# A change to a kernel

A Trainium2 kernel in raw Bass. Each change is traced through the code before it is run; then its result is given, and at the end why.

## The inputs

The reference program's inputs, by name, type and shape:

~~~text
L0_attn_x: float32 [16, 1024, 256]
L0_attn_W_ret: float32 [256, 256]
L0_attn_b_ret: float32 [256]
L0_attn_ln1_scale: float32 [256]
L0_attn_ln1_bias: float32 [256]
L0_attn_W1: float32 [256, 1024]
L0_attn_b1: float32 [1024]
L0_attn_W2: float32 [1024, 256]
L0_attn_b2: float32 [256]
L0_attn_ln2_scale: float32 [256]
L0_attn_ln2_bias: float32 [256]
L0_ffn_W_fc: float32 [1024, 256]
L0_ffn_ln_w: float32 [1024]
L0_ffn_ln_b: float32 [1024]
L0_ffn_W_proj: float32 [256, 1024]
~~~

## The kernel

This version passes the check below.

~~~python
from contextlib import ExitStack
import concourse.bass as bass
from concourse import mybir
F32 = mybir.dt.float32
F16 = mybir.dt.float16
U32 = mybir.dt.uint32
ALU = mybir.AluOpType
ACT = mybir.ActivationFunctionType
AX_X = mybir.AxisListType.X
P = 128
H = 256
F = 1024
KC = H // P
FC = F // P
TILES = 4
TOK = TILES * P
HALF = 512
NG = 4
LAG = 2
LAG2 = 3
EARLY1 = 1
EARLY = 2
SQ = 3
NORM_SCALE = 2.0 ** 10
PART_SCALE = 2.0 ** 14
GATE_SCALE = 2.0 ** 6
EPS = 1e-5
class Step:
    def __init__(self, pair, offset):
        self.pair, self.offset = pair, offset
    def shift(self, n):
        return Step(self.pair, self.offset + n)
    @property
    def parity(self):
        return self.offset % 2
    def value(self, per, n):
        return self.pair * (2 * per) + (self.offset * per + n)
def preln_retention_ffn_ternary_kernel(nc, x, W_ret, b_ret, ln1_scale, ln1_bias, W1, b1, W2, b2,
                                       ln2_scale, ln2_bias, W_fc, ln_w, ln_b, W_proj, out):
    B, S, _ = x.shape
    BLOCKS = B * S // TOK
    assert S == 2 * TOK and BLOCKS % 2 == 0
    x_flat = x.rearrange("b s d -> (b s) d")
    out_flat = out.rearrange("b s d -> (b s) d")
    with ExitStack() as ctx:
        def sb(name, shape, dt=F32):
            return ctx.enter_context(nc.sbuf_tensor(name, shape, dt))
        def sem(name):
            return ctx.enter_context(nc.semaphore(name))
        wret_hi, wret_lo = sb("wret_hi", [P, KC, H], F16), sb("wret_lo", [P, KC, H], F16)
        w1_hi, w1_lo = sb("w1_hi", [P, KC, F], F16), sb("w1_lo", [P, KC, F], F16)
        w2_hi, w2_lo = sb("w2_hi", [P, FC, H], F16), sb("w2_lo", [P, FC, H], F16)
        qfc = sb("qfc", [P, KC, F], F16)
        qproj = sb("qproj", [P, FC, H], F16)
        wret_raw, w1_raw = sb("wret_raw", [P, KC, H]), sb("w1_raw", [P, KC, F])
        wfc_raw, wproj_raw = sb("wfc_raw", [P, FC, H]), sb("wproj_raw", [P, KC, F])
        bret_col, s1_col, bias1_col = sb("bret_col", [P, KC]), sb("s1_col", [P, KC]), sb("bias1_col", [P, KC])
        b1_col, lnw_col, lnb_col = sb("b1_col", [P, FC]), sb("lnw_col", [P, FC]), sb("lnb_col", [P, FC])
        s1_row, hbias_row, b2_row = sb("s1_row", [P, H]), sb("hbias_row", [P, H]), sb("b2_row", [P, H])
        s2_row, bias2_row = sb("s2_row", [P, H]), sb("bias2_row", [P, H])
        cs_row, bp_row = sb("cs_row", [P, H]), sb("bp_row", [P, H])
        gate_col = sb("gate_col", [P, FC])
        ident, ones = sb("ident", [P, P]), sb("ones", [P, P])
        halves = sb("halves", [P, TOK])
        expo = sb("expo", [P, TILES])
        abs_sum = sb("abs_sum", [P, 2])
        thr, nthr = sb("thr", [P, 2]), sb("nthr", [P, 2])
        peak, peak_all = sb("peak", [P, 5]), sb("peak_all", [P, 5])
        pow2, ipow2 = sb("pow2", [P, 5]), sb("ipow2", [P, 5])
        part_inv = sb("part_inv", [P, 5])
        w1_peak, w1_inv = sb("w1_peak", [P, KC]), sb("w1_inv", [P, KC])
        ret_scale, w1_scale, w2_scale, gate_back = (sb(n, [P, 1]) for n in
                                                    ("ret_scale", "w1_scale", "w2_scale", "gate_back"))
        x_in, x_bias = sb("x_in", [P, 2, TILES, H]), sb("x_bias", [P, 2, TILES, H])
        x0, hs, xhat = sb("x0", [P, TILES, H]), sb("hs", [P, TILES, H]), sb("xhat", [P, TILES, H])
        h_res = sb("h_res", [P, 2, TILES, H])
        z = sb("z", [P, TILES, H])
        x1, x2 = sb("x1", [P, 2, TILES, H]), sb("x2", [P, TILES, H])
        g2 = sb("g2", [P, FC, TOK])
        square = sb("square", [P, SQ, TOK])
        g_sum = sb("g_sum", [P, 2, TOK])
        y = sb("y", [P, 2, TILES, H])
        x0T_hi, x0T_lo = sb("x0T_hi", [P, KC, TOK], F16), sb("x0T_lo", [P, KC, TOK], F16)
        xhT_hi, xhT_lo = sb("xhT_hi", [P, KC, TOK], F16), sb("xhT_lo", [P, KC, TOK], F16)
        x2T_hi, x2T_lo = sb("x2T_hi", [P, KC, TOK], F16), sb("x2T_lo", [P, KC, TOK], F16)
        tanh, ret = sb("tanh", [P, KC, TOK]), sb("ret", [P, 2, KC, TOK])
        g1T_hi, g1T_lo = sb("g1T_hi", [P, FC, TOK], F16), sb("g1T_lo", [P, FC, TOK], F16)
        g2T_hi, g2T_lo = sb("g2T_hi", [P, FC, TOK], F16), sb("g2T_lo", [P, FC, TOK], F16)
        def over(buffer, pattern, **sizes):
            return buffer[:].rearrange(pattern, **sizes)
        scratch = [g2[:, 4 * n:4 * n + 4].rearrange("p c n -> p (c n)") for n in range(2)]
        qproj_f = over(y, "p s t n -> p (s t) n")
        w2_raw = over(x1, "p s t n -> p (s t) n")
        lhs_bc = [buffer[:].bitcast(F32).rearrange("p c (e n) -> p (c e) n", n=P)[:, 0:FC] for buffer in (g2T_hi, g2T_lo)]
        LN = ("x", "h", "z", "1")
        bn = {n: sb(f"bn_{n}", [P, TILES, 6]) for n in LN}
        mv = {n: sb(f"mv_{n}", [P, TILES, 2]) for n in LN}
        neg_mean = {n: sb(f"neg_mean_{n}", [P, TILES]) for n in LN}
        var_eps = {n: sb(f"var_eps_{n}", [P, TILES]) for n in LN + ("g",)}
        rstd = {n: sb(f"rstd_{n}", [P, TILES]) for n in LN + ("g",)}
        g_back = sb("g_back", [P, TILES])
        neg_mean_g, mean_sq, mean2 = (sb(n, [P, TILES]) for n in ("neg_mean_g", "mean_sq", "mean2"))
        acc = [ctx.enter_context(nc.psum_tensor(f"acc{j}", [P, 2, H], F32)) for j in range(2)]
        ring = [ctx.enter_context(nc.psum_tensor(f"ring{j}", [P, HALF], F32)) for j in range(NG)]
        front = [ctx.enter_context(nc.psum_tensor(f"front{j}", [P, HALF], F32)) for j in range(2)]
        w_loaded, q_loaded, v_loaded = sem("w_loaded"), sem("q_loaded"), sem("v_loaded")
        pool_setup, dve_setup, act_setup, pe_setup = (sem(n) for n in
                                                      ("pool_setup", "dve_setup", "act_setup", "pe_setup"))
        x_loaded, y_stored = [sem("x_loaded0"), sem("x_loaded1")], [sem("y_stored0"), sem("y_stored1")]
        bn_done = {n: sem(f"bn_done_{n}") for n in LN}
        mv_done = {n: sem(f"mv_done_{n}") for n in LN}
        st_ready = {n: sem(f"st_ready_{n}") for n in LN + ("g",)}
        rs_done = {n: sem(f"rs_done_{n}") for n in LN + ("g",)}
        x0_ready, xbias_ready = sem("x0_ready"), sem("xbias_ready")
        x0_transposed, x0_hi, x0_lo = sem("x0_transposed"), sem("x0_hi"), sem("x0_lo")
        gates_ready, tanh_ready, scan_ready = sem("gates_ready"), sem("tanh_ready"), sem("scan_ready")
        ret_back, hs_ready = sem("ret_back"), sem("hs_ready")
        xhat_ready, hmul_done, hres_ready = sem("xhat_ready"), sem("hmul_done"), sem("hres_ready")
        xh_transposed, xh_hi, xh_lo = sem("xh_transposed"), sem("xh_hi"), sem("xh_lo")
        up1, gelu1, g1_hi, g1_lo = sem("up1"), sem("gelu1"), sem("g1_hi"), sem("g1_lo")
        down1, z_ready = sem("down1"), sem("z_ready")
        zn_done, zmul_done, x1_ready = sem("zn_done"), sem("zmul_done"), sem("x1_ready")
        x2_ready, x1b_ready, gback_ready = sem("x2_ready"), sem("x1b_ready"), sem("gback_ready")
        x2_transposed, x2_hi, x2_lo = sem("x2_transposed"), sem("x2_hi"), sem("x2_lo")
        up2, gelu2 = sem("up2"), sem("gelu2")
        g2_hi, g2_lo, squared = sem("g2_hi"), sem("g2_lo"), sem("squared")
        g_added, sq_added = sem("g_added"), sem("sq_added")
        g_totals, g_means, g_diff = sem("g_totals"), sem("g_means"), sem("g_diff")
        down2, centred, y_ready = sem("down2"), sem("centred"), sem("y_ready")
        block = ctx.enter_context(nc.Block())
        def steps(engine, step, first, between=None):
            for k in range(-2, first):
                if k == 1 and between:
                    between()
                step(Step(0, k))
            last = BLOCKS - 2
            with engine.Fori(0, (last - first) // 2) as pair:
                step(Step(pair, first), middle=True)
                step(Step(pair, first + 1), middle=True)
            for k in range(last, BLOCKS + 2):
                step(Step(0, k))
        def wait_alone(engine, past, past_value, semaphore, value):
            if not isinstance(value, int):
                engine.compute_val(value)
            engine.wait_ge(past, past_value)
            engine.wait_ge(semaphore, value)
        def runs(k, middle, shift):
            return middle or 0 <= k.offset + shift < BLOCKS
        def add_chunk(engine, b, n, c, src, slots, done, added):
            engine.wait_ge(done, b.value(FC, c + 1))
            if c > 1:
                engine.wait_ge(added, b.value(FC - 1, c - 1))
            engine.tensor_tensor(g_sum[:, n], src[:, 0] if c == 1 else g_sum[:, n], src[:, c % slots], ALU.add)\
                .then_inc(added, 1)
        def half_pairs(b):
            return b.pair + b.offset // 2
        @block.sync
        def _(sp):
            def load(k):
                sp.dma_start(x_in[:, k.parity], x_flat[bass.ts(k.value(1, 0), TOK), :]
                             .rearrange("(t p) d -> p t d", p=P)).then_inc(x_loaded[k.parity], 16)
            load(Step(0, 0))
            for dst, src in ((w1_raw, W1), (w2_raw, W2), (wret_raw, W_ret)):
                sp.dma_start(dst[:], src.rearrange("(c p) d -> p c d", p=P)).then_inc(w_loaded, 16)
            load(Step(0, 1))
            for dst, src in ((wfc_raw, W_fc), (wproj_raw, W_proj)):
                sp.dma_start(dst[:], src.rearrange("(c p) d -> p c d", p=P)).then_inc(q_loaded, 16)
            def step(k, middle=False):
                if runs(k, middle, 3) and runs(k, middle, 1):
                    sp.wait_ge(xbias_ready, k.shift(1).value(1, 1))
                    load(k.shift(3))
                if runs(k, middle, -2):
                    b = k.shift(-2)
                    sp.wait_ge(y_ready, b.value(1, 1))
                    sp.dma_start(out_flat[bass.ts(b.value(1, 0), TOK), :].rearrange("(t p) d -> p t d", p=P),
                                 y[:, b.parity]).then_inc(y_stored[b.parity], 16)
            for k in range(-1, 3):
                step(Step(0, k))
            with sp.Fori(0, (BLOCKS - 3 - 3) // 2) as pair:
                step(Step(pair, 3), middle=True)
                step(Step(pair, 4), middle=True)
            for k in range(BLOCKS - 3, BLOCKS + 2):
                step(Step(0, k))
            for s in y_stored:
                sp.wait_ge(s, 16 * BLOCKS // 2)
        @block.gpsimd
        def _(pool):
            pool.memset(ident[:], 0.0).then_inc(pool_setup, 1)
            pool.memset(ones[:], 1.0).then_inc(pool_setup, 1)
            pool.memset(halves[:], 0.5).then_inc(pool_setup, 1)
            pool.memset(expo[:], -0.5).then_inc(pool_setup, 1)
            pool.wait_ge(pool_setup, 4)
            pool.affine_select(out=ident[:], in_=ident[:], compare_op=ALU.not_equal, fill=1.0,
                               base=0, pattern=[[-1, P]], channel_multiplier=1).then_inc(pool_setup, 1)
            pool.wait_ge(dve_setup, PEAKS)
            pool.partition_all_reduce(peak_all[:], peak[:], P, bass.bass_isa.ReduceOp.max)\
                .then_inc(pool_setup, 1)
            pool.wait_ge(dve_setup, SCALES)
            def inverse_root(n, b):
                pool.wait_ge(st_ready[n], b.value(1, 1))
                pool.tensor_tensor(rstd[n][:], var_eps[n][:], expo[:], ALU.pow).then_inc(rs_done[n], 1)
                wait_alone(pool, pool_setup, 6, rs_done[n], b.value(1, 1))
            def normalise(dst, src, n, done):
                for t in range(TILES):
                    last = pool.tensor_scalar(dst[:, t], src[:, t], neg_mean[n][:, t:t + 1],
                                              rstd[n][:, t:t + 1], ALU.add, ALU.mult)
                last.then_inc(done, 1)
            def over_tiles(row):
                return row[:, None, :].to_broadcast([P, TILES, H])
            def step(k, middle=False):
                if runs(k, middle, -2):
                    b = k.shift(-2)
                    inverse_root("g", b)
                    pool.tensor_scalar(g_back[:], rstd["g"][:], gate_back[:, 0:1], None, ALU.mult)\
                        .then_inc(gback_ready, 1)
                if runs(k, middle, -1):
                    b = k.shift(-1)
                    inverse_root("1", b)
                    normalise(x2, x1[:, b.parity], "1", x2_ready)
                    pool.wait_ge(x2_ready, b.value(1, 1))
                    if not middle and b.offset == 0:
                        pool.wait_ge(dve_setup, SETUP_END)
                    pool.tensor_tensor(x1[:, b.parity], x1[:, b.parity], over_tiles(bp_row), ALU.add)\
                        .then_inc(x1b_ready, 1)
                if runs(k, middle, 1):
                    b = k.shift(1)
                    if not middle and b.offset == 0:
                        pool.wait_ge(x_loaded[0], 16)
                    pool.tensor_tensor(x_bias[:, b.parity], x_in[:, b.parity], over_tiles(bias2_row), ALU.add)\
                        .then_inc(xbias_ready, 1)
                    inverse_root("h", b)
                    normalise(xhat, hs, "h", xhat_ready)
                    pool.wait_ge(xhat_ready, b.value(1, 1))
                    pool.tensor_tensor(h_res[:, b.parity], xhat[:], over_tiles(s1_row), ALU.mult)\
                        .then_inc(hmul_done, 1)
                    pool.wait_ge(hmul_done, b.value(1, 1))
                    pool.tensor_tensor(h_res[:, b.parity], h_res[:, b.parity], over_tiles(hbias_row), ALU.add)\
                        .then_inc(hres_ready, 1)
                if runs(k, middle, 2):
                    b = k.shift(2)
                    inverse_root("x", b)
                    normalise(x0, x_in[:, b.parity], "x", x0_ready)
                if runs(k, middle, -1):
                    for c in range(1, FC):
                        add_chunk(pool, k.shift(-1), 1, c, square, SQ, squared, sq_added)
                if runs(k, middle, 0):
                    inverse_root("z", k)
                    normalise(x1[:, k.parity], z, "z", zn_done)
                    pool.wait_ge(zn_done, k.value(1, 1))
                    pool.tensor_tensor(x1[:, k.parity], x1[:, k.parity], over_tiles(s2_row), ALU.mult)\
                        .then_inc(zmul_done, 1)
                    pool.wait_ge(zmul_done, k.value(1, 1))
                    pool.tensor_tensor(x1[:, k.parity], x1[:, k.parity], x_bias[:, k.parity], ALU.add)\
                        .then_inc(x1_ready, 1)
            steps(pool, step, 2)
        @block.scalar
        def _(act):
            cols = ((s1_col, ln1_scale), (bias1_col, ln1_bias), (b1_col, b1), (lnw_col, ln_w), (lnb_col, ln_b),
                    (bret_col, b_ret))
            rows = ((s1_row, ln1_scale), (hbias_row, ln1_bias), (b2_row, b2), (s2_row, ln2_scale),
                    (bias2_row, ln2_bias))
            for dst, src in cols:
                with nc.allow_non_contiguous_dma("a few hundred elements, once"):
                    act.dma_start(dst[:], src.rearrange("(c p) -> p c", p=P)).then_inc(v_loaded, 16)
            for dst, src in rows:
                act.dma_start(dst[:], src.partition_broadcast(P)).then_inc(v_loaded, 16)
            act.wait_ge(w_loaded, 16 * 3)
            act.wait_ge(dve_setup, SCALES)
            act.activation(wret_hi[:], wret_raw[:], ACT.Copy, scale=part_inv[:, 0:1]).then_inc(act_setup, 1)
            for kc in range(KC):
                act.activation(w1_hi[:, kc], w1_raw[:, kc], ACT.Copy, scale=w1_inv[:, kc:kc + 1])\
                    .then_inc(act_setup, 1)
            act.activation(w2_hi[:], w2_raw, ACT.Copy, scale=part_inv[:, 2:3]).then_inc(act_setup, 1)
            act.wait_ge(q_loaded, 16 * 2)
            for n, raw in enumerate((wfc_raw, wproj_raw)):
                act.activation(scratch[n], raw[:].rearrange("p c d -> p (c d)"), ACT.Abs,
                               accum_out=abs_sum[:, n:n + 1]).then_inc(act_setup, 1)
            def high_parts(b, dst, transposed, done):
                for m in range(KC):
                    act.wait_ge(transposed, b.value(KC, m + 1))
                    act.activation(dst[:, m], front[m][:], ACT.Copy).then_inc(done, 1)
            def gelu_second(b, c):
                act.wait_ge(up2, b.value(FC, c + 1))
                act.activation(g2[:, c], ring[c % NG][:], ACT.Gelu, scale=1.0 / NORM_SCALE).then_inc(gelu2, 1)
            def gelu_and_high(k, c):
                g = ring[c % NG]
                act.wait_ge(up1, k.value(FC, c + 1))
                act.activation(g[:], g[:], ACT.Gelu_apprx_tanh, bias=b1_col[:, c:c + 1],
                               scale=w1_scale[:, 0:1]).then_inc(gelu1, 1)
                act.wait_ge(gelu1, k.value(FC, c + 1))
                act.activation(g1T_hi[:, c], g[:], ACT.Copy, scale=part_inv[:, 4:5]).then_inc(g1_hi, 1)
            def step(k, middle=False):
                for c in range(FC):
                    if runs(k, middle, 0):
                        gelu_and_high(k, c)
                    if c == X0T_AT and runs(k, middle, 1):
                        high_parts(k.shift(1), x0T_hi, x0_transposed, x0_hi)
                    if c == GATES_AT and runs(k, middle, 1):
                        for m in range(KC):
                            act.wait_ge(gates_ready, k.shift(1).value(KC, m + 1))
                            act.activation(tanh[:, m], front[m][:], ACT.Tanh, bias=bret_col[:, m:m + 1],
                                           scale=ret_scale[:, 0:1]).then_inc(tanh_ready, 1)
                    if c == X2T_AT and runs(k, middle, -1):
                        high_parts(k.shift(-1), x2T_hi, x2_transposed, x2_hi)
                if runs(k, middle, -1):
                    gelu_second(k.shift(-1), 0)
                for c in range(FC):
                    if runs(k, middle, -1):
                        b = k.shift(-1)
                        if c + 1 < FC:
                            gelu_second(b, c + 1)
                        act.wait_ge(gelu2, b.value(FC, c + 1))
                        act.activation(g2T_hi[:, c], g2[:, c], ACT.Copy, scale=gate_col[:, c:c + 1])\
                            .then_inc(g2_hi, 1)
                        if c >= SQ:
                            act.wait_ge(sq_added, b.value(FC - 1, max(c - SQ, 1)))
                        act.activation(square[:, c % SQ], g2[:, c], ACT.Square).then_inc(squared, 1)
                    if c == XHAT_AT and runs(k, middle, 1):
                        high_parts(k.shift(1), xhT_hi, xh_transposed, xh_hi)
            steps(act, step, 2)
        @block.vector
        def _(dve):
            count = [0]
            def link(instruction):
                count[0] += 1
                instruction.then_inc(dve_setup, 1)
                dve.wait_ge(dve_setup, count[0])
            def largest(n, src):
                link(dve.tensor_reduce(out=peak[:, n:n + 1], in_=src, axis=AX_X, op=ALU.max,
                                       apply_absolute_value=True))
            dve.wait_ge(v_loaded, 16 * 11)
            dve.wait_ge(w_loaded, 16 * 3)
            link(dve.tensor_reduce(out=w1_peak[:], in_=w1_raw[:], axis=AX_X, op=ALU.max,
                                   apply_absolute_value=True))
            link(dve.tensor_tensor(w1_peak[:], w1_peak[:], s1_col[:], ALU.mult))
            dve.wait_ge(pe_setup, PE_BIAS)
            link(dve.tensor_tensor(b1_col[:], front[0][:, 0:FC], b1_col[:], ALU.add))
            for n, src in enumerate((wret_raw[:].rearrange("p c n -> p (c n)"), w1_peak[:],
                                     w2_raw.rearrange("p c n -> p (c n)"), lnw_col[:], b1_col[:])):
                largest(n, src)
            assert count[0] == PEAKS
            dve.wait_ge(pool_setup, 6)
            link(dve.scalar_tensor_tensor(peak_all[:, 4:5], peak_all[:, 1:2], float(H), peak_all[:, 4:5],
                                          ALU.mult, ALU.add))
            link(dve.tensor_scalar(peak_all[:], peak_all[:], 2.0 ** -60, None, ALU.max))
            link(dve.tensor_single_scalar(pow2[:].bitcast(U32), peak_all[:].bitcast(U32), 0x7F800000,
                                          ALU.bitwise_and))
            link(dve.reciprocal(ipow2[:], pow2[:]))
            link(dve.tensor_scalar(part_inv[:], ipow2[:], PART_SCALE, None, ALU.mult))
            link(dve.tensor_scalar(w1_inv[:], s1_col[:], part_inv[:, 1:2], None, ALU.mult))
            link(dve.tensor_scalar(ret_scale[:], pow2[:, 0:1], 0.5 / (NORM_SCALE * PART_SCALE), None, ALU.mult))
            link(dve.tensor_scalar(w1_scale[:], pow2[:, 1:2], 1.0 / (NORM_SCALE * PART_SCALE), None, ALU.mult))
            link(dve.tensor_scalar(w2_scale[:], pow2[:, 2:3], pow2[:, 4:5], None, ALU.mult))
            link(dve.tensor_scalar(w2_scale[:], w2_scale[:], PART_SCALE ** -2, None, ALU.mult))
            link(dve.tensor_scalar(gate_back[:], pow2[:, 3:4], 1.0 / GATE_SCALE, None, ALU.mult))
            link(dve.tensor_scalar(gate_col[:], lnw_col[:], ipow2[:, 3:4], GATE_SCALE, ALU.mult, ALU.mult))
            link(dve.tensor_scalar(bret_col[:], bret_col[:], 0.5, None, ALU.mult))
            link(dve.tensor_scalar(s1_row[:], s1_row[:], 1.0 / NORM_SCALE, None, ALU.mult))
            link(dve.tensor_tensor(hbias_row[:], hbias_row[:], b2_row[:], ALU.add))
            assert count[0] == SCALES
            dve.wait_ge(act_setup, 1)
            link(dve.scalar_tensor_tensor(wret_lo[:], wret_raw[:], part_inv[:, 0:1], wret_hi[:],
                                          ALU.mult, ALU.subtract))
            for kc in range(KC):
                dve.wait_ge(act_setup, 2 + kc)
                link(dve.scalar_tensor_tensor(w1_lo[:, kc], w1_raw[:, kc], w1_inv[:, kc:kc + 1], w1_hi[:, kc],
                                              ALU.mult, ALU.subtract))
            dve.wait_ge(act_setup, 2 + KC)
            link(dve.scalar_tensor_tensor(w2_lo[:], w2_raw, part_inv[:, 2:3], w2_hi[:], ALU.mult, ALU.subtract))
            assert count[0] == PARTS
            def ternary():
                dve.wait_ge(pe_setup, PE_SUMS)
                link(dve.tensor_scalar(thr[:], ring[0][:, 0:2], 0.5 / (H * F), 0.5e-6, ALU.mult, ALU.add))
                link(dve.tensor_scalar(nthr[:], thr[:], -1.0, None, ALU.mult))
                for n, raw in enumerate((wfc_raw, wproj_raw)):
                    flat = raw[:].rearrange("p c d -> p (c d)")
                    link(dve.tensor_scalar(scratch[n], flat, nthr[:, n:n + 1], None, ALU.is_lt))
                    link(dve.scalar_tensor_tensor(flat, flat, thr[:, n:n + 1], scratch[n],
                                                  ALU.is_gt, ALU.subtract))
                assert count[0] == TERNARY
                for c in range(FC):
                    link(dve.tensor_scalar(lhs_bc[0][:, c], ones[:], gate_col[:, c:c + 1], None, ALU.mult))
                    link(dve.tensor_scalar(lhs_bc[1][:, c], ones[:], lnb_col[:, c:c + 1], None, ALU.mult))
                assert count[0] == TERNARY + 2 * FC
            def ternary_back():
                for n in range(4):
                    dve.wait_ge(pe_setup, PE_SUMS + n + 1)
                    kc, c0 = n // 2, 4 * (n % 2)
                    link(dve.tensor_copy(qfc[:, kc, c0 * P:(c0 + 4) * P], ring[n][:]))
                for n in range(4):
                    dve.wait_ge(pe_setup, PE_SUMS + 4 + n + 1)
                    link(dve.tensor_copy(qproj[:, 2 * n:2 * n + 2].rearrange("p c d -> p (c d)"), ring[n][:]))
                    link(dve.tensor_copy(qproj_f[:, 2 * n:2 * n + 2].rearrange("p c d -> p (c d)"), ring[n][:]))
                assert count[0] == BACK
                dve.wait_ge(pe_setup, PE_ROWS)
                link(dve.tensor_copy(cs_row[:], acc[0][:, 0]))
                link(dve.tensor_copy(bp_row[:], acc[1][:, 0]))
                assert count[0] == SETUP_END
            def statistics(n, b, src, var_scale, eps):
                for t in range(TILES):
                    last = dve.bn_stats(bn[n][:, t], src[:, t])
                last.then_inc(bn_done[n], 1)
                wait_alone(dve, dve_setup, PARTS, bn_done[n], b.value(1, 1))
                for t in range(TILES):
                    last = dve.bn_aggr(mv[n][:, t], bn[n][:, t])
                last.then_inc(mv_done[n], 1)
                dve.wait_ge(mv_done[n], b.value(1, 1))
                dve.tensor_scalar(neg_mean[n][:], mv[n][:, :, 0], -1.0, None, ALU.mult)
                dve.tensor_scalar(var_eps[n][:], mv[n][:, :, 1], var_scale, eps, ALU.mult, ALU.add)\
                    .then_inc(st_ready[n], 1)
            def low_parts(b, dst_hi, dst_lo, hi_done, lo_done):
                for m in range(KC):
                    dve.wait_ge(hi_done, b.value(KC, m + 1))
                    dve.tensor_tensor(dst_lo[:, m], front[m][:], dst_hi[:, m], ALU.subtract).then_inc(lo_done, 1)
            def finish(b, middle):
                dve.wait_ge(g_totals, b.value(1, 1))
                dve.tensor_scalar(neg_mean_g[:], front[0][:, 0:TILES], -1.0 / F, None, ALU.mult).then_inc(g_means, 1)
                dve.tensor_scalar(mean_sq[:], front[0][:, TILES:2 * TILES], 1.0 / F, EPS, ALU.mult, ALU.add)\
                    .then_inc(g_means, 1)
                dve.wait_ge(g_means, b.value(3, 1))
                dve.tensor_tensor(mean2[:], neg_mean_g[:], neg_mean_g[:], ALU.mult).then_inc(g_means, 1)
                dve.wait_ge(g_means, b.value(3, 3))
                dve.tensor_tensor(mean2[:], mean_sq[:], mean2[:], ALU.subtract).then_inc(g_diff, 1)
                dve.wait_ge(g_diff, b.value(1, 1))
                dve.tensor_scalar(var_eps["g"][:], mean2[:], EPS, None, ALU.max).then_inc(st_ready["g"], 1)
                if middle or b.offset >= 2:
                    dve.wait_ge(y_stored[b.parity], half_pairs(b) * 16)
                dve.wait_ge(down2, b.value(1, 1))
                for t in range(TILES):
                    last = dve.scalar_tensor_tensor(y[:, b.parity, t], cs_row[:], neg_mean_g[:, t:t + 1],
                                                    acc[t // 2][:, t % 2], ALU.mult, ALU.add)
                last.then_inc(centred, 1)
            def finish_out(b):
                dve.wait_ge(gback_ready, b.value(1, 1))
                dve.wait_ge(x1b_ready, b.value(1, 1))
                dve.wait_ge(centred, b.value(1, 1))
                for t in range(TILES):
                    last = dve.scalar_tensor_tensor(y[:, b.parity, t], y[:, b.parity, t], g_back[:, t:t + 1],
                                                    x1[:, b.parity, t], ALU.mult, ALU.add)
                last.then_inc(y_ready, 1)
            def step(k, middle=False):
                if runs(k, middle, -2):
                    finish(k.shift(-2), middle)
                for c in range(FC):
                    if runs(k, middle, 0):
                        dve.wait_ge(g1_hi, k.value(FC, c + 1))
                        dve.scalar_tensor_tensor(g1T_lo[:, c], ring[c % NG][:], part_inv[:, 4:5], g1T_hi[:, c],
                                                 ALU.mult, ALU.subtract).then_inc(g1_lo, 1)
                    if c == FINISH_AT and runs(k, middle, -2):
                        finish_out(k.shift(-2))
                    if c == X0T_AT and runs(k, middle, 1):
                        low_parts(k.shift(1), x0T_hi, x0T_lo, x0_hi, x0_lo)
                    if c == GATES_AT and runs(k, middle, 1):
                        b = k.shift(1)
                        for m in range(KC):
                            dve.wait_ge(tanh_ready, b.value(KC, m + 1))
                            first = b.parity == 0
                            dve.tensor_tensor_scan(ret[:, b.parity, m], halves[:], tanh[:, m],
                                                   -2.0 if first else ret[:, 0, m, TOK - 1:TOK],
                                                   ALU.mult, ALU.add).then_inc(scan_ready, 1)
                    if c == STAT1_AT and runs(k, middle, -1):
                        b = k.shift(-1)
                        dve.wait_ge(x1_ready, b.value(1, 1))
                        statistics("1", b, x1[:, b.parity], NORM_SCALE ** -2, EPS * NORM_SCALE ** -2)
                    if c == RET_AT and runs(k, middle, 1):
                        b = k.shift(1)
                        for j in range(2):
                            dve.wait_ge(ret_back, b.value(2, j + 1))
                            dve.scalar_tensor_tensor(hs[:, 2 * j:2 * j + 2].rearrange("p t d -> p (t d)"),
                                                     front[j][:], NORM_SCALE / 4,
                                                     x0[:, 2 * j:2 * j + 2].rearrange("p t d -> p (t d)"),
                                                     ALU.mult, ALU.add).then_inc(hs_ready, 1)
                        dve.wait_ge(hs_ready, b.value(2, 2))
                        statistics("h", b, hs, NORM_SCALE ** -2, EPS)
                    if c == X2T_AT and runs(k, middle, -1):
                        low_parts(k.shift(-1), x2T_hi, x2T_lo, x2_hi, x2_lo)
                    if c == STATX_AT and runs(k, middle, 2):
                        b = k.shift(2)
                        dve.wait_ge(x_loaded[b.parity], half_pairs(b) * 16 + 16)
                        statistics("x", b, x_in[:, b.parity], NORM_SCALE ** -2, EPS * NORM_SCALE ** -2)
                if runs(k, middle, 0):
                    dve.wait_ge(down1, k.value(1, 1))
                    dve.wait_ge(hres_ready, k.value(1, 1))
                    for j in range(2):
                        dve.scalar_tensor_tensor(z[:, 2 * j:2 * j + 2], acc[j][:], w2_scale[:, 0:1],
                                                 h_res[:, k.parity, 2 * j:2 * j + 2], ALU.mult, ALU.add)\
                            .then_inc(z_ready, 1)
                for c in range(FC):
                    if runs(k, middle, -1):
                        b = k.shift(-1)
                        if c > 0:
                            add_chunk(dve, b, 0, c, g2, FC, gelu2, g_added)
                        dve.wait_ge(g2_hi, b.value(FC, c + 1))
                        dve.scalar_tensor_tensor(g2T_lo[:, c], g2[:, c], gate_col[:, c:c + 1],
                                                 g2T_hi[:, c], ALU.mult, ALU.subtract).then_inc(g2_lo, 1)
                    if c == XHAT_AT and runs(k, middle, 1):
                        low_parts(k.shift(1), xhT_hi, xhT_lo, xh_hi, xh_lo)
                    if c == STATZ_AT and runs(k, middle, 0):
                        dve.wait_ge(z_ready, k.value(2, 2))
                        statistics("z", k, z, 1.0, EPS)
                if not middle and k.offset == -1:
                    ternary()
            steps(dve, step, 4, ternary_back)
        @block.tensor
        def _(pe):
            def transposes(src, done):
                for m in range(KC):
                    for t in range(TILES):
                        last = pe.transpose(front[m][:, t * P:(t + 1) * P], src[:, t, m * P:(m + 1) * P], ident[:])
                    last.then_inc(done, 1)
            pe.wait_ge(w_loaded, 16 * 3)
            pe.wait_ge(v_loaded, 16 * 11)
            pe.wait_ge(pool_setup, 5)
            for c in range(FC):
                for kc in range(KC):
                    last = pe.matmul(front[0][:, c:c + 1], w1_raw[:, kc, c * P:(c + 1) * P], bias1_col[:, kc:kc + 1],
                                     start=(kc == 0), stop=(kc == KC - 1))
            last.then_inc(pe_setup, 1)
            pe.wait_ge(act_setup, 2 + KC + 2)
            pe.matmul(ring[0][:, 0:2], ones[:], abs_sum[:], start=True, stop=True).then_inc(pe_setup, 1)
            pe.wait_ge(dve_setup, PARTS)
            def ternary():
                pe.wait_ge(dve_setup, TERNARY)
                for kc in range(KC):
                    for c0 in (0, 4):
                        for c in range(c0, c0 + 4):
                            last = pe.transpose(ring[2 * kc + c0 // 4][:, (c - c0) * P:(c - c0 + 1) * P],
                                                wfc_raw[:, c, kc * P:(kc + 1) * P], ident[:])
                        last.then_inc(pe_setup, 1)
                for n in range(4):
                    pe.wait_ge(dve_setup, TERNARY + 2 * FC + n + 1)
                    for c in (2 * n, 2 * n + 1):
                        for kc in range(KC):
                            last = pe.transpose(ring[n][:, ((c % 2) * KC + kc) * P:((c % 2) * KC + kc + 1) * P],
                                                wproj_raw[:, kc, c * P:(c + 1) * P], ident[:])
                    last.then_inc(pe_setup, 1)
                pe.wait_ge(dve_setup, BACK)
                pe.wait_ge(z_ready, 2)
                for n in range(2):
                    for c in range(FC):
                        last = pe.matmul(acc[n][:, 0], lhs_bc[n][:, c], qproj_f[:, c],
                                         start=(c == 0), stop=(c == FC - 1))
                last.then_inc(pe_setup, 1)
                pe.wait_ge(dve_setup, SETUP_END)
            def products(dst, parts, first=True, last=True, **kw):
                for n, (lhsT, rhs) in enumerate(parts):
                    mm = pe.matmul(dst, lhsT, rhs, start=first and n == 0, stop=last and n == len(parts) - 1, **kw)
                return mm
            def up_first(k, c):
                cols = slice(c * P, (c + 1) * P)
                products(ring[c % NG][:], [
                    p for kc in range(KC) for p in ((w1_hi[:, kc, cols], xhT_hi[:, kc]),
                                                    (w1_hi[:, kc, cols], xhT_lo[:, kc]),
                                                    (w1_lo[:, kc, cols], xhT_hi[:, kc]))]).then_inc(up1, 1)
            def down_first(k, c):
                pe.wait_ge(g1_lo, k.value(FC, c + 1))
                for t in range(TILES):
                    cols = slice(t * P, (t + 1) * P)
                    mm = products(acc[t // 2][:, t % 2], ((g1T_hi[:, c, cols], w2_hi[:, c]),
                                                          (g1T_hi[:, c, cols], w2_lo[:, c]),
                                                          (g1T_lo[:, c, cols], w2_hi[:, c])),
                                  first=c == 0 and t % 2 == 0, last=c == FC - 1, skip_group_check=True)
                if c == FC - 1:
                    mm.then_inc(down1, 1)
            def up_second(b, c):
                if c >= NG:
                    pe.wait_ge(gelu2, b.value(FC, c - NG + 1))
                products(ring[c % NG][:], [
                    (qfc[:, kc, c * P:(c + 1) * P], part[:, kc])
                    for kc in range(KC) for part in (x2T_hi, x2T_lo)]).then_inc(up2, 1)
            def totals(b):
                pe.wait_ge(g_added, b.value(FC - 1, FC - 1))
                pe.wait_ge(sq_added, b.value(FC - 1, FC - 1))
                for n in range(2):
                    for t in range(TILES):
                        last = pe.matmul(front[0][:, n * TILES + t:n * TILES + t + 1], g_sum[:, n, t * P:(t + 1) * P],
                                         ones[:, 0:1], start=n == 0 and t == 0, stop=True, skip_group_check=True)
                last.then_inc(g_totals, 1)
            def down_second(b, c):
                pe.wait_ge(g2_lo, b.value(FC, c + 1))
                for t in range(TILES):
                    cols = slice(t * P, (t + 1) * P)
                    mm = products(acc[t // 2][:, t % 2], ((g2T_hi[:, c, cols], qproj[:, c]),
                                                          (g2T_lo[:, c, cols], qproj[:, c])),
                                  first=c == 0 and t % 2 == 0, last=c == FC - 1, skip_group_check=True)
                if c == FC - 1:
                    mm.then_inc(down2, 1)
            def starts_early(k, middle):
                return middle or k.offset > 1
            def step(k, middle=False):
                if runs(k, middle, 0) and not starts_early(k, middle):
                    pe.wait_ge(xh_lo, k.value(KC, KC))
                if not middle and k.offset == 0:
                    pe.wait_ge(dve_setup, PARTS + 1)
                for c in range(FC + LAG):
                    if c < FC and runs(k, middle, 0) and not (c < EARLY1 and starts_early(k, middle)):
                        up_first(k, c)
                    if c >= LAG and runs(k, middle, 0):
                        if c == LAG and (middle or k.offset >= 2):
                            pe.wait_ge(centred, k.shift(-2).value(1, 1))
                        down_first(k, c - LAG)
                    if c == TOTALS_AT and runs(k, middle, -2):
                        totals(k.shift(-2))
                    if c == X0T_AT and runs(k, middle, 1):
                        if runs(k, middle, -2):
                            pe.wait_ge(g_means, k.shift(-2).value(3, 2))
                        pe.wait_ge(x0_ready, k.shift(1).value(1, 1))
                        transposes(x0, x0_transposed)
                    if c == GATES_AT and runs(k, middle, 1):
                        pe.wait_ge(x0_lo, k.shift(1).value(KC, KC))
                        for m in range(KC):
                            cols = slice(m * P, (m + 1) * P)
                            products(front[m][:], [
                                p for kc in range(KC) for p in ((wret_hi[:, kc, cols], x0T_hi[:, kc]),
                                                                (wret_hi[:, kc, cols], x0T_lo[:, kc]),
                                                                (wret_lo[:, kc, cols], x0T_hi[:, kc]))])\
                                .then_inc(gates_ready, 1)
                    if c == RET_AT and runs(k, middle, 1):
                        b = k.shift(1)
                        pe.wait_ge(scan_ready, b.value(KC, KC))
                        for t in range(TILES):
                            for m in range(KC):
                                mm = pe.transpose(front[t // 2][:, (t % 2) * H + m * P:(t % 2) * H + (m + 1) * P],
                                                  ret[:, b.parity, m, t * P:(t + 1) * P], ident[:])
                            if t % 2:
                                mm.then_inc(ret_back, 1)
                    if c == X2T_AT and runs(k, middle, -1):
                        if runs(k, middle, 1):
                            pe.wait_ge(hs_ready, k.shift(1).value(2, 2))
                        pe.wait_ge(x2_ready, k.shift(-1).value(1, 1))
                        transposes(x2, x2_transposed)
                    ahead = c - (FC + LAG - 1 - EARLY)
                    if 0 <= ahead < EARLY and runs(k, middle, -1):
                        if ahead == 0:
                            pe.wait_ge(x2_lo, k.shift(-1).value(KC, KC))
                        up_second(k.shift(-1), ahead)
                for c in range(EARLY, FC + LAG2):
                    if runs(k, middle, -1):
                        if c < FC:
                            up_second(k.shift(-1), c)
                        if c >= LAG2:
                            if c == LAG2 and runs(k, middle, 0):
                                pe.wait_ge(z_ready, k.value(2, 2))
                            ahead = c - (FC + LAG2 - 1 - EARLY1)
                            if 0 <= ahead < EARLY1 and runs(k, middle, 1) and starts_early(k.shift(1), middle):
                                if ahead == 0:
                                    pe.wait_ge(xh_lo, k.shift(1).value(KC, KC))
                                up_first(k.shift(1), ahead)
                            down_second(k.shift(-1), c - LAG2)
                    if c == XHAT_AT and runs(k, middle, 1):
                        pe.wait_ge(xhat_ready, k.shift(1).value(1, 1))
                        transposes(xhat, xh_transposed)
            steps(pe, step, 2, ternary)
X0T_AT, GATES_AT, STAT1_AT, RET_AT, X2T_AT = 1,3,2,5,6
TOTALS_AT = 1
FINISH_AT, STATX_AT = 3,4
XHAT_AT, STATZ_AT = 2,7
PEAKS = 3 + 5
SCALES = PEAKS + 15
PARTS = SCALES + 2 + KC
TERNARY = PARTS + 6
BACK = TERNARY + 2 * FC + 4 + 8
SETUP_END = BACK + 2
PE_BIAS = 1
PE_SUMS = 2
PE_ROWS = PE_SUMS + 8 + 1
_INS = ["L0_attn_x", "L0_attn_W_ret", "L0_attn_b_ret", "L0_attn_ln1_scale", "L0_attn_ln1_bias", "L0_attn_W1",
        "L0_attn_b1", "L0_attn_W2", "L0_attn_b2", "L0_attn_ln2_scale", "L0_attn_ln2_bias", "L0_ffn_W_fc",
        "L0_ffn_ln_w", "L0_ffn_ln_b", "L0_ffn_W_proj"]
_OUTS = [((16, 1024, 256), "float32")]
def kernel(**inputs):
    import numpy as _np
    import concourse.bacc as _bacc
    from concourse import mybir as _mybir
    from concourse.bass_utils import run_bass_kernel_spmd as _run
    nc = _bacc.Bacc("TRN2", target_bir_lowering=False, num_devices=1)
    arrays, args = {}, []
    for name in _INS:
        a = _np.ascontiguousarray(inputs[name])
        arrays[f"in_{name}_dram"] = a
        args.append(nc.dram_tensor(f"in_{name}_dram", a.shape, _mybir.dt.from_np(a.dtype), kind="ExternalInput").ap())
    for i, (shape, dtype) in enumerate(_OUTS):
        dt = _mybir.dt.from_np(_np.dtype(dtype))
        args.append(nc.dram_tensor(f"out_{i}_dram", shape, dt, kind="ExternalOutput").ap())
    preln_retention_ffn_ternary_kernel(nc, *args)
    r = _run(nc, [arrays], core_ids=[0])
    got = tuple(r.results[0][f"out_{i}_dram"] for i in range(len(_OUTS)))
    return got[0]
~~~

## The check

Each version is built for the chip and then run in the instruction-level simulator with its race detector on. The run must end, and the outputs must be finite and agree with the reference within bounds. A version can fail by a data race, a semaphore race, a deadlock, NaN or inf, wrong values, a read of memory that it has not written, or a refusal by the build. The simulator fills memory that was never written with NaN and refuses most reads of bytes that still belong to an earlier tile.

## Change 1, to the kernel above

~~~diff
--- before.py
+++ after.py
@@ -413,23 +413,25 @@
                     dve.wait_ge(hi_done, b.value(KC, m + 1))
                     dve.tensor_tensor(dst_lo[:, m], front[m][:], dst_hi[:, m], ALU.subtract).then_inc(lo_done, 1)
             def finish(b, middle):
-                dve.wait_ge(g_totals, b.value(1, 1))
-                dve.tensor_scalar(neg_mean_g[:], front[0][:, 0:TILES], -1.0 / F, None, ALU.mult).then_inc(g_means, 1)
-                dve.tensor_scalar(mean_sq[:], front[0][:, TILES:2 * TILES], 1.0 / F, EPS, ALU.mult, ALU.add)\
+                dve.wait_ge(g_totals, b.value(2, 1))
+                dve.tensor_scalar(neg_mean_g[:], front[1][:, 0:TILES], -1.0 / F, None, ALU.mult).then_inc(g_means, 1)
+                dve.wait_ge(g_means, b.value(3, 1))
+                if middle or b.offset >= 2:
+                    dve.wait_ge(y_stored[b.parity], half_pairs(b) * 16)
+                dve.wait_ge(down2, b.value(1, 1))
+                for t in range(TILES):
+                    last = dve.scalar_tensor_tensor(y[:, b.parity, t], cs_row[:], neg_mean_g[:, t:t + 1],
+                                                    acc[t // 2][:, t % 2], ALU.mult, ALU.add)
+                last.then_inc(centred, 1)
+            def variance_g(b):
+                dve.wait_ge(g_totals, b.value(2, 2))
+                dve.tensor_scalar(mean_sq[:], front[1][:, TILES:2 * TILES], 1.0 / F, EPS, ALU.mult, ALU.add)\
                     .then_inc(g_means, 1)
-                dve.wait_ge(g_means, b.value(3, 1))
                 dve.tensor_tensor(mean2[:], neg_mean_g[:], neg_mean_g[:], ALU.mult).then_inc(g_means, 1)
                 dve.wait_ge(g_means, b.value(3, 3))
                 dve.tensor_tensor(mean2[:], mean_sq[:], mean2[:], ALU.subtract).then_inc(g_diff, 1)
                 dve.wait_ge(g_diff, b.value(1, 1))
                 dve.tensor_scalar(var_eps["g"][:], mean2[:], EPS, None, ALU.max).then_inc(st_ready["g"], 1)
-                if middle or b.offset >= 2:
-                    dve.wait_ge(y_stored[b.parity], half_pairs(b) * 16)
-                dve.wait_ge(down2, b.value(1, 1))
-                for t in range(TILES):
-                    last = dve.scalar_tensor_tensor(y[:, b.parity, t], cs_row[:], neg_mean_g[:, t:t + 1],
-                                                    acc[t // 2][:, t % 2], ALU.mult, ALU.add)
-                last.then_inc(centred, 1)
             def finish_out(b):
                 dve.wait_ge(gback_ready, b.value(1, 1))
                 dve.wait_ge(x1b_ready, b.value(1, 1))
@@ -446,6 +448,8 @@
                         dve.wait_ge(g1_hi, k.value(FC, c + 1))
                         dve.scalar_tensor_tensor(g1T_lo[:, c], ring[c % NG][:], part_inv[:, 4:5], g1T_hi[:, c],
                                                  ALU.mult, ALU.subtract).then_inc(g1_lo, 1)
+                    if c == TOTALS_AT[1] - 1 and runs(k, middle, -2):
+                        variance_g(k.shift(-2))
                     if c == FINISH_AT and runs(k, middle, -2):
                         finish_out(k.shift(-2))
                     if c == X0T_AT and runs(k, middle, 1):
@@ -503,8 +507,10 @@
             steps(dve, step, 4, ternary_back)
         @block.tensor
         def _(pe):
-            def transposes(src, done):
+            def transposes(src, done, totals_of=None):
                 for m in range(KC):
+                    if m == 1 and totals_of:
+                        pe.wait_ge(g_means, totals_of.value(3, 2))
                     for t in range(TILES):
                         last = pe.transpose(front[m][:, t * P:(t + 1) * P], src[:, t, m * P:(m + 1) * P], ident[:])
                     last.then_inc(done, 1)
@@ -568,13 +574,11 @@
                 products(ring[c % NG][:], [
                     (qfc[:, kc, c * P:(c + 1) * P], part[:, kc])
                     for kc in range(KC) for part in (x2T_hi, x2T_lo)]).then_inc(up2, 1)
-            def totals(b):
-                pe.wait_ge(g_added, b.value(FC - 1, FC - 1))
-                pe.wait_ge(sq_added, b.value(FC - 1, FC - 1))
-                for n in range(2):
-                    for t in range(TILES):
-                        last = pe.matmul(front[0][:, n * TILES + t:n * TILES + t + 1], g_sum[:, n, t * P:(t + 1) * P],
-                                         ones[:, 0:1], start=n == 0 and t == 0, stop=True, skip_group_check=True)
+            def totals(b, n):
+                pe.wait_ge((g_added, sq_added)[n], b.value(FC - 1, FC - 1))
+                for t in range(TILES):
+                    last = pe.matmul(front[1][:, n * TILES + t:n * TILES + t + 1], g_sum[:, n, t * P:(t + 1) * P],
+                                     ones[:, 0:1], start=n == 0 and t == 0, stop=True, skip_group_check=True)
                 last.then_inc(g_totals, 1)
             def down_second(b, c):
                 pe.wait_ge(g2_lo, b.value(FC, c + 1))
@@ -599,13 +603,11 @@
                         if c == LAG and (middle or k.offset >= 2):
                             pe.wait_ge(centred, k.shift(-2).value(1, 1))
                         down_first(k, c - LAG)
-                    if c == TOTALS_AT and runs(k, middle, -2):
-                        totals(k.shift(-2))
+                    if c in TOTALS_AT and runs(k, middle, -2):
+                        totals(k.shift(-2), TOTALS_AT.index(c))
                     if c == X0T_AT and runs(k, middle, 1):
-                        if runs(k, middle, -2):
-                            pe.wait_ge(g_means, k.shift(-2).value(3, 2))
                         pe.wait_ge(x0_ready, k.shift(1).value(1, 1))
-                        transposes(x0, x0_transposed)
+                        transposes(x0, x0_transposed, k.shift(-2) if runs(k, middle, -2) else None)
                     if c == GATES_AT and runs(k, middle, 1):
                         pe.wait_ge(x0_lo, k.shift(1).value(KC, KC))
                         for m in range(KC):
@@ -651,8 +653,8 @@
                         pe.wait_ge(xhat_ready, k.shift(1).value(1, 1))
                         transposes(xhat, xh_transposed)
             steps(pe, step, 2, ternary)
-X0T_AT, GATES_AT, STAT1_AT, RET_AT, X2T_AT = 1,3,2,5,6
-TOTALS_AT = 1
+X0T_AT, GATES_AT, STAT1_AT, RET_AT, X2T_AT = 2,4,2,6,7
+TOTALS_AT = (0, 1)
 FINISH_AT, STATX_AT = 3,4
 XHAT_AT, STATZ_AT = 2,7
 PEAKS = 3 + 5
~~~

### Trace

1. The hunks in order.
- `finish`: reads sums from `front[1][:, 0:TILES]` after `g_totals` 2b+1, increments `g_means` once, and goes straight to the `y` / `centred` work. The mean-square, difference and `var_eps["g"]` lines move to a new `variance_g`, which waits `g_totals` 2b+2.
- DVE `step`: calls `variance_g` at c == `TOTALS_AT[1] - 1` = 0.
- `transposes`: optional wait on `g_means` before m = 1 (`front[1]`).
- `totals(b, n)`: one half per call, into `front[1]`, with one `g_totals` increment each.
- PE `step`: calls at c in (0, 1); X0T passes the wait into `transposes`.
- Constants: X0T 2, GATES 4, STAT1 2, RET 6, X2T 7.

2. Semaphore values. `value(2, n)` is 4·pair + 2·offset + n, so block b gives 2b+1 and 2b+2. `totals` increments on the last matmul of each half, which yields exactly these. `g_means` still gets three increments per block: neg_mean 3b+1, mean_sq 3b+2, mean2 3b+3, all from DVE in that queue order. PE's `totals_of.value(3, 2)` therefore covers both reads of `front[1]`. `neg_mean_g` is read by the centring and by mean2 after `dve.wait_ge(g_means, b.value(3, 1))`. The counts agree.

3. Does `front[1]` still hold live data when `totals(b, 0)` clears its bits at PE step k, c = 0 (b = k-2)? For k from 2 to 31 the last use is the xhat transposes of step k-1. `pe.wait_ge(xh_lo, k.shift(1).value(KC, KC))` in that step precedes the early `up_first`, and `xh_lo` follows the ScalarE read through `xh_hi`. For k = 32 and 33 the last use is the x2 transposes, and `pe.wait_ge(x2_lo, ...)` closes it.

4. Accumulate flags. Only n == 0, t == 0 has start, which clears the written bits of the bank. Columns 1 to 7 then find clear bits and overwrite. Nothing writes `front[1]` between c = 0 and c = 1: X0T comes after both halves. Columns 4..7 receive plain values in the second call, so the numbers are right if the accesses are ordered.

5. Is the m = 0 x0 transpose into `front[0]` safe without the old wait? Totals no longer live there, and the earlier xhat readers are covered by the `xh_lo` wait of step 3. It is safe. For k = 32, X0T does not run and X2T writes `front[1]`. It waits `x2_ready` 32, which Pool raises after `inverse_root("g", 30)`, which needs `st_ready["g"]`, raised after DVE waited `g_means` 3b+3. That is closed too.

6. Deadlock at a middle step k. DVE `finish` needs the first half (PE c = 0) and `down2` from step k-1. DVE c = 0 needs `g1_hi` of chunk 0, whose `up_first` was issued early. `variance_g` needs PE c = 1, whose only new wait is `sq_added`, raised by Pool in its step k-1. PE c = 2 needs `centred` and `g_means` 3b+2, both by then available. ScalarE at c = 2 has done its chunk 2 before X0T, and `up_first(k, 2)` precedes X0T on PE. There is no cycle here.

7. The shifted positions. GATES at PE c = 4 needs `x0_lo`, produced by DVE at c = 2. RET at c = 6 needs scans from DVE c = 4. X2T at c = 7 needs `hs_ready` from DVE c = 6.
 At PE c = 7 also `ahead` = 7 - 7 = 0, and the transposes stand before `pe.wait_ge(x2_lo, ...)` in that iteration. `x2_lo` comes from DVE c = 7, which needs `up_first(k, 7)`, issued at the top of the same PE iteration.
 `up_second(b, 0)` then overwrites `ring[0]` (chunk 4), whose last DVE read is earlier in the queue than the low parts waited for. The DVE and ScalarE loops run to c = 7, so X2T still executes. This closes.

8. What orders the second half's writes against the DVE read of the first half? PE at c = 0: four matmuls to `front[1][:, 0:4]`, `g_totals` to 2b+1. DVE: `dve.wait_ge(g_totals, b.value(2, 1))`, then `tensor_scalar(neg_mean_g[:], front[1][:, 0:TILES], ...)`. PE at c = 1: `up_first(k, 1)` into `ring[1]` if it runs, with no wait, then `pe.wait_ge((g_added, sq_added)[n], ...)` with n = 1, then four matmuls into `front[1][:, 4:8]`.
 `sq_added` comes from Pool step k-1, which does not depend on DVE's `finish(b)`. The wait on `g_means` stands at c = 2, after the second half. So DVE's read and PE's write have no order in either direction.

9. Are the columns enough to separate them? `front` is `[P, HALF]` fp32: 512 × 4 = 2048 bytes, one bank. Columns 0..3 and 4..7 share it on all 128 partitions. The Trainium skill's PSUM page states that a TensorE write and a VectorE read on the same bank and quadrant collide even at disjoint columns, and that the hardware does not arbitrate: guarding must be by bank and quadrant, not by address.

10. Can it overlap in time? At k = 33 `up_first` does not run, so PE goes from the first half to the `sq_added` wait directly. Those squares were summed during Pool step 32, and DVE leaves its `g_totals` wait just as PE issues the second half. In middle steps six matmuls lie between, but DVE can be late from the previous step's tail, so only timing separates them. Before the change both halves preceded the single `g_totals` increment, and the next write to that bank waited on `g_means` 3b+2.

11. The second read, mean_sq in `variance_g`, waits 2b+2, and the next write to `front[1]` is the m = 1 transpose behind 3b+2. `mean2` and `var_eps["g"]` reuse, Pool's read included, is covered by `gback_ready` in the preceding `finish_out`. These are clean.

12. Weighing. Values, counts, written bits and waits hold, and no cycle is found. The one fault is the unordered pair on bank `front[1]`: DVE reading the sums while PE writes the squares. The pair is missing an order at every block from the first, k = 2. It shows if the detector judges PSUM by bank; judged by bytes, the columns are disjoint and the version would run clean. Forecast: a data race in the form of a PSUM bank conflict.

Verdict before the run: it fails with a data race (chance of passing: 30 in 100).

### Result

The version failed with a data race.

~~~text
PsumBankConflict: PSUM bank conflict (core 0): DVE READ(front1) and the earlier PE WRITE(front1) both use PSUM bank 7, partitions 0-31, and nothing orders them: the earlier instruction is PE instruction #585 and engine DVE is only synchronized with PE instructions through #575.
Prior Instruction I-3488 :  PE Matmult out=[dt.float32@front1_set+7:[[512, 128], [1, 1]]] in=[dt.float32@ones_set:[[128, 128], [1, 1]], dt.float32@g_sum_set+896:[[1024, 128], [1, 128]]] start_tensor_calc=False stop_tensor_calc=True tile_size=(128, 128) tile_position=(0, 0)  update:S[g_totals]++1
Current Instruction I-1722 : DVE TensorScalarPtr wait:S[g_totals]>=1 out=[dt.float32@neg_mean_g_set:[[4, 128], [1, 4]]] in=[dt.float32@front1_set:[[512, 128], [1, 4]], -0.0009765625] op0=AluOpType.mult reverse0=False op1=AluOpType.bypass reverse1=False apply_transpose=False is_tensor_scalar_addr=False is_scalar_tensor_tensor=False is_tensor_tensor_scan=False negate_second_output=False  update:S[g_means]++1
~~~

## Trying a fix

Step 8 found this: the DVE read behind `g_totals` >= 1 is block 0's first half, and PE #585 writes the second half in bank 7; DVE knows PE only through #575. A repair can hold that half until `g_means` reaches 3b+1; other reads are already guarded.

~~~diff
--- before.py
+++ after.py
@@ -577,4 +577,6 @@
             def totals(b, n):
                 pe.wait_ge((g_added, sq_added)[n], b.value(FC - 1, FC - 1))
+                if n == 1:
+                    pe.wait_ge(g_means, b.value(3, 1))
                 for t in range(TILES):
                     last = pe.matmul(front[1][:, n * TILES + t:n * TILES + t + 1], g_sum[:, n, t * P:(t + 1) * P],
~~~

The `neg_mean_g` read raises `g_means` to 3b+1, so the second half follows it. DVE reaches that read after only its step k-1 tail and PE's c = 0 half, and `down2` is waited later, so no cycle appears. The next bank write keeps 3b+2. The risk is a fault of the shifted positions hidden behind the first report; tracing their buffers and semaphores shows none, so a pass is likely. Chance of passing: 90 in 100.

The patched version passed the check.

The pass confirms that the added wait orders the bank's accesses and closes no cycle; the patched version was not run on a chip. The patch cures the fault. It gives up the overlap of the sum read with the square matmuls, but centring still does not wait for the second half. "The next bank write keeps 3b+2" is false at k = 31 and 32, where `x2_ready` holds it, and at k = 33, where none follows.

## Why change 1 failed

Two engines' accesses to one PSUM bank and the same 32-partition quadrant must be ordered, whatever their columns; the message and the Trainium skill's PSUM page say so. Before the change, both halves preceded the single `g_totals` increment, so DVE read only after all eight matmuls. On a chip, change 1 could fail too: the skill states that overlapping accesses raise `PSUM_COLLISION` and colliding reads mostly return wrong data. Change 1 was not run on a chip.

The trace in hindsight. Steps 8 and 9 decided it, and both hold. Step 11 is false as a general statement in "the next write to `front[1]` is the m = 1 transpose behind 3b+2". In steps k = 31 and 32 X0T does not run, since `runs(k, middle, 1)` needs k + 1 below 32; the next writer is the x2 transpose, held by `x2_ready`, which Pool raises after its wait on `st_ready["g"]`. In k = 33 no transpose follows. The ordering verdict there survives. Step 10's last sentence fails in the same way: in the original kernel too, the next write to the sums' bank in steps k = 31 and 32 was the x2 transpose, held through `x2_ready` and not by a wait on `g_means` 3b+2. The result settles step 12's doubt: between two engines, the checker judges PSUM accesses by bank and 32-partition quadrant, not bytes. The patched version's pass agrees with step 6's finding of no cycle, as it keeps the same shifted positions.

To carry over. When one completion increment over a PSUM bank is split in two so that a reader starts after the first half, check whether the second half writes the same bank and any of the same quadrants. If it does, order it against the read: disjoint columns do not separate two engines' accesses there.
